# A change to a kernel

A Trainium2 kernel in raw Bass. Each change is traced through the code before it is run; then its result is given, and at the end why.

## The inputs

From the reference program:

~~~python
kernel_name = 'mk_recurrent_d1_jaxref_r8_f1a464'
_drawn_inputs = setup_inputs
def setup_inputs(seed: int=0):
    np.random.seed(seed)
    _w = jnp.asarray
    def _L0_attn_setup():
        import jax, jax.numpy as jnp
        import numpy as np
        HIDDEN = 256
        HEADS = 16
        HEAD_DIM = HIDDEN // HEADS
        NEG = -10000000000.0
        key = jax.random.key(seed)
        k1, k2, k3 = jax.random.split(key, 3)
        x = jax.random.normal(k1, (2, 256, HIDDEN), dtype=jnp.float32)
        w_qkv = jax.random.normal(k2, (HIDDEN, 3 * HIDDEN), dtype=jnp.float32) / np.sqrt(HIDDEN)
        w_out = jax.random.normal(k3, (HIDDEN, HIDDEN), dtype=jnp.float32) / np.sqrt(HIDDEN)
        return {'x': x, 'w_qkv': w_qkv, 'w_out': w_out}
    _L0_attn_in = _L0_attn_setup()
    def _L0_ffn_setup():
        import jax, jax.numpy as jnp
        import numpy as np
        N_BLOCKS = 6
        DIM = 256
        HIDDEN = 4 * DIM
        LN_EPS = 1e-05
        W_SCALE = 0.02
        def _block(x, w1, b1, w2, b2):
            h = jax.nn.gelu(jnp.einsum('bsd,hd->bsh', x, w1) + b1, approximate=False)
            return jnp.einsum('bsh,dh->bsd', h, w2) + b2 + x
        def _layernorm(x, g, b):
            mu = jnp.mean(x, axis=-1, keepdims=True)
            var = jnp.mean(jnp.square(x - mu), axis=-1, keepdims=True)
            return (x - mu) * jax.lax.rsqrt(var + LN_EPS) * g + b
        key = jax.random.key(seed)
        ks = jax.random.split(key, 4)
        x = jax.random.normal(ks[0], (4, 256, DIM), dtype=jnp.float32)
        W1 = jax.random.normal(ks[1], (N_BLOCKS, HIDDEN, DIM), dtype=jnp.float32) * W_SCALE
        B1 = jnp.zeros((N_BLOCKS, HIDDEN), dtype=jnp.float32)
        W2 = jax.random.normal(ks[2], (N_BLOCKS, DIM, HIDDEN), dtype=jnp.float32) * W_SCALE
        B2 = jnp.zeros((N_BLOCKS, DIM), dtype=jnp.float32)
        LN_G = jnp.ones((N_BLOCKS - 1, DIM), dtype=jnp.float32)
        LN_B = jnp.zeros((N_BLOCKS - 1, DIM), dtype=jnp.float32)
        return {'x': x, 'W1': W1, 'B1': B1, 'W2': W2, 'B2': B2, 'LN_G': LN_G, 'LN_B': LN_B}
    _L0_ffn_in = _L0_ffn_setup()
    _d = {'L0_attn_x': _L0_attn_in['x'], 'L0_attn_w_qkv': _L0_attn_in['w_qkv'], 'L0_attn_w_out': _L0_attn_in['w_out'], 'L0_ffn_W1': _L0_ffn_in['W1'], 'L0_ffn_B1': _L0_ffn_in['B1'], 'L0_ffn_W2': _L0_ffn_in['W2'], 'L0_ffn_B2': _L0_ffn_in['B2'], 'L0_ffn_LN_G': _L0_ffn_in['LN_G'], 'L0_ffn_LN_B': _L0_ffn_in['LN_B']}
    _x0 = _d['L0_attn_x']
    _d['L0_attn_x'] = jax.random.normal(jax.random.fold_in(jax.random.key(seed), 1), (4, 1024, 256), dtype=_x0.dtype)
    del _x0
    return _d
def setup_inputs(seed=0):
    import zlib
    import numpy as np
    out = dict(_drawn_inputs(seed))
    spreads = {'L0_ffn_B1': (0.0, 0.8),
     'L0_ffn_B2': (0.0, 0.363),
     'L0_ffn_LN_G': (1.0, 0.568),
     'L0_ffn_LN_B': (0.0, 0.443)}
    factors = {}
    for name, (base, spread) in spreads.items():
        noise = np.random.default_rng([zlib.crc32(name.encode()), seed]).standard_normal(out[name].shape)
        drawn = base * np.exp(spread * noise) if base else spread * noise
        out[name] = jnp.asarray(drawn.astype(out[name].dtype))
    for name, factor in factors.items():
        out[name] = (out[name] * factor).astype(out[name].dtype)
    return out
~~~

## The kernel

This version passes the check below. Parts that the changes do not touch are left out, as marked.

~~~python
from contextlib import ExitStack
import concourse.bass as bass
from concourse import mybir
F32 = mybir.dt.float32
F32R = mybir.dt.float32r
BF16 = mybir.dt.bfloat16
ALU = mybir.AluOpType
ACT = mybir.ActivationFunctionType
AX_X = mybir.AxisListType.X
P = 128
BATCH, SEQ, DIM = 4, 1024, 256
TOK = BATCH * SEQ
HEADS, HD = 16, 16
HALVES = DIM // P
GT = 512
TILES = GT // P
GROUPS = TOK // GT
PAIRS = GROUPS // 2
BLOCKS = 6
HID = 4 * DIM
CH = HID // P
EPS = 1e-5
HG = 4
QT = SEQ // P
BANK = 512
PARTS = 2
STACK = 3 * HD
ROWS = STACK + PARTS
SIDE = P // 2
SPARE = SIDE - STACK
PAIR = 2
N_GROUPS = BATCH * HG
AHEAD = 10
LOADS = 4
RELOADS = 3
PAIR_BUFS = 3
BLOCK = 2 * HD
NB = BANK // BLOCK
NEG = -1.0e30
class Bufs:
    def __init__(self, nc, ctx):
        self.nc, self.ctx = nc, ctx
    def sb(self, name, shape, dt=F32):
        return self.ctx.enter_context(self.nc.sbuf_tensor(name, shape, dt))
    def ps(self, name, shape, dt=F32):
        return self.ctx.enter_context(self.nc.psum_tensor(name, shape, dt))
    def sem(self, name):
        return self.ctx.enter_context(self.nc.semaphore(name))
def max_pieces():
    pieces = []
    for qt in range(QT):
        for half in range(1 + qt // HG):
            keys = min(P * (qt + 1) - BANK * half, BANK)
            columns = min(BANK // keys, PAIR)
            pieces += [(qt, half, c, columns, keys) for c in range(0, PAIR, columns)]
    return pieces
PIECES = max_pieces()
NP = len(PIECES)
TURN_AFTER = 4
STORES = 2 * PARTS * 16
def lay_out_stacks(sp, scratch, ones, n, laid):
    bt, hg = divmod(n, HG)
    for to, src, order in ((scratch["sq"], scratch["q"], (0, 0, 1)), (scratch["sk"], scratch["k"], (0, 1, 0))):
        for side in range(2):
            first = HG * HD * hg + PAIR * HD * side
            for r, part in enumerate(order):
                rows = src[first:first + PAIR * HD, part, SEQ * bt:SEQ * (bt + 1)].rearrange("(c d) n -> d c n", d=HD)
                sp.dma_start(to[n, SIDE * side + r * HD:SIDE * side + (r + 1) * HD, :, :], rows).then_inc(laid, 16)
    for name, first, rows in (("sk", STACK, SPARE), ("sq", STACK, SPARE), ("sk", SIDE + STACK, PARTS)):
        to = scratch[name][n, first:first + rows, :, :].rearrange("a c (t q) -> a (c t) q", q=P)
        sp.dma_start(to, ones[0:rows].broadcast_to([rows, PAIR * QT, P])).then_inc(laid, 16)
LAYING = 2 * 2 * 3 + 3
def load_stacks(sp, scratch, to_q, to_k, n, loaded):
    for to, src in ((to_q, scratch["sq"]), (to_k, scratch["sk"])):
        for side in range(2):
            rows = slice(SIDE * side, SIDE * side + ROWS)
            sp.dma_start(to[rows, :, :].bitcast(F32), src[n, rows, :, :]).then_inc(loaded, 16)
def reload_k(sp, scratch, to_k, n, loaded):
    rows = slice(0, SIDE + STACK)
    sp.dma_start(to_k[rows, :, :].bitcast(F32), scratch["sk"][n, rows, :, :]).then_inc(loaded, 16)
def reload_q(sp, scratch, to_q, n, loaded):
    for rows in (slice(0, SIDE + STACK), slice(SIDE + STACK, SIDE + ROWS)):
        sp.dma_start(to_q[rows, :, :].bitcast(F32), scratch["sq"][n, rows, :, :]).then_inc(loaded, 16)
def stack_views(tensors):
    return [t[:].rearrange("p (c n) -> p c n", n=SEQ) for t in tensors]
def load_values(sp, scratch, keep, bt):
    sp.dma_start(keep["vb"][(AHEAD + bt) % 2], scratch["v"][bt]).then_inc(keep["v_loaded"][bt % 2], 16)
def augment(nc, pool, keep, n):
    bt, hg = divmod(n, HG)
    pool.wait_ge(keep["v_loaded"][bt % 2], 16 * (bt // 2 + 1))
    values = keep["vb"][(AHEAD + bt) % 2][:, :, HG * HD * hg:HG * HD * (hg + 1)].rearrange("p t (h d) -> p t h d", d=HD)
    nc.gpsimd.tensor_copy(keep["va"][n % 2][:, :, :, 0:HD], values).then_inc(keep["v_ready"], 1)
class MaxSearch:
    def __init__(s, nc, b, scratch, keep):
# ... lines 95 to 97 left out
        s.causal, s.ident = keep["causal"], keep["ident"]
        s.unused = b.sb("x_unused", [P, 2, 2, BANK], BF16)
        s.mx = [b.sb(f"x_mx{u}", [P, 2, HG, QT]) for u in range(2)]
        s.nm = b.sb("x_nm", [P, PARTS, HG * QT])
# ... lines 102 to 113 left out
    def of_side(s, m, side):
        return s.apart[m % 2] if side and m < AHEAD else s.q[m % 2]
    def load(s, sp, m):
        if m >= 2:
            sp.wait_ge(s.done, s.at[m - 2, NP - 1] + 1)
        if m >= AHEAD:
            rows = slice(0, SIDE + STACK)
            sp.dma_start(s.q[m % 2][rows, :, :].bitcast(F32), s.scratch["sq"][m, rows, :, :]).then_inc(s.loaded[m % 2], 16)
            sp.dma_start(s.k[m % 2][rows, :, :].bitcast(F32), s.scratch["sk"][m, rows, :, :]).then_inc(s.loaded[m % 2], 16)
            return
        for side in range(2):
            rows = slice(SIDE * side, SIDE * side + STACK)
            sp.dma_start(s.of_side(m, side)[rows, :, :].bitcast(F32), s.scratch["sq"][m, rows, :, :]).then_inc(s.loaded[m % 2], 16)
            sp.dma_start(s.k[m % 2][rows, :, :].bitcast(F32), s.scratch["sk"][m, rows, :, :]).then_inc(s.loaded[m % 2], 16)
    def store(s, sp, m):
        sp.wait_ge(s.maxed, 2 * s.at[m, NP] + 2)
        for part in range(PARTS):
            for side in range(2):
                first = part * HG * QT + side * PAIR * QT
                row = SIDE * side + STACK + part
                to = s.scratch["sq"][m, row:row + 1, :, :].rearrange("a c (t q) -> a (c t) q", q=P)
                sp.dma_start(to, s.nmt[first:first + PAIR * QT, :]).then_inc(s.stored, 16)
    def pe_visit(s, pe, s_ps, v, whole):
        m, p = s.visits[v]
        if p == NP:
            pe.wait_ge(s.nm_ready, m + 1)
            pe.wait_ge(s.maxed, 2 * v)
            s.nc.tensor.transpose(s_ps[0:PARTS * HG * QT, 0, 0:P], s.nm[:].rearrange("p a m -> p (a m)"), s.ident[:]).then_inc(s.done, 1)
            return
        if p == 0:
            pe.wait_ge(s.loaded[m % 2], 16 * sum(LOADS if i < AHEAD else 2 for i in range(m % 2, m + 1, 2)))
        qt, half, first, columns, keys = PIECES[p]
        for c in range(columns):
            for side in range(2):
                if c == 0 and v:
                    pe.wait_ge(s.maxed, 2 * v - 1 + side)
                rows = slice(0, P) if whole else slice(SIDE * side, SIDE * side + STACK)
                i = s.nc.tensor.matmul(s_ps[:, side, c * keys:(c + 1) * keys], s.of_side(m, side)[rows, first + c, qt * P:(qt + 1) * P],
                                       s.k[m % 2][rows, first + c, half * BANK:half * BANK + keys], start=True, stop=True)
        i.then_inc(s.done, 1)
    def dve_visit(s, dve, s_ps, v):
        m, p = s.visits[v]
        dve.wait_ge(s.done, v + 1)
        if p == NP:
            if m:
                dve.wait_ge(s.stored, STORES * m)
            s.nc.vector.tensor_copy(s.nmt[:], s_ps[0:PARTS * HG * QT, 0, 0:P]).then_inc(s.maxed, 2)
            return
        qt, half, first, columns, keys = PIECES[p]
        mx = s.mx[m % 2]
        if qt // HG != half:
            s.nc.vector.reduce_max(mx[:, half, first::PAIR, qt], s_ps[:, :, 0:keys], AX_X).then_inc(s.maxed, 2)
        else:
            for side in range(2):
                for c in range(columns):
                    h = PAIR * side + first + c
                    i = s.nc.vector.tensor_tensor_reduce(s.unused[:, v % 2, side, c * keys:(c + 1) * keys], s_ps[:, side, c * keys:(c + 1) * keys],
                                                         s.causal[:, BANK - keys:BANK], 1.0, NEG, ALU.add, ALU.max, mx[:, half, h:h + 1, qt])
                i.then_inc(s.maxed, 1)
        if m and p < 3:
            s.dve_negate(dve, m - 1, p)
    def dve_negate(s, dve, m, step):
        mx, nc = s.mx[m % 2], s.nc
        flat = mx[:, 0, :, :].rearrange("p h t -> p (h t)")
        if step == 0:
            dve.wait_ge(s.maxed, 2 * s.at[m, NP - 1] + 2)
            nc.vector.tensor_tensor(mx[:, 0, :, QT // 2:QT], mx[:, 0, :, QT // 2:QT], mx[:, 1, :, QT // 2:QT], ALU.max).then_inc(s.chain, 1)
        elif step == 1:
            dve.wait_ge(s.chain, 2 * m + 1)
            nc.vector.tensor_scalar(s.nm[:, 0, :].bitcast(F32R), flat, -1.0, None, ALU.mult).then_inc(s.chain, 1)
        else:
            dve.wait_ge(s.chain, 2 * m + 2)
            nc.vector.scalar_tensor_tensor(s.nm[:, 1, :].bitcast(F32R), flat, -1.0, s.nm[:, 0, :], ALU.mult, ALU.subtract).then_inc(s.nm_ready, 1)
def weight_piece(sp, keep, w1t, w2t, i, g, loaded):
    w1v = w1t.rearrange("i (c p) h -> i p c h", p=P)
    sp.dma_start(keep["raw1"][g % 2], w1v[i][:, :, P * g:P * (g + 1)]).then_inc(loaded[g % 2], 16)
    sp.dma_start(keep["raw2"][g % 2], w2t[i, P * g:P * (g + 1), :]).then_inc(loaded[g % 2], 16)
def split_piece(nc, dve, keep, par, g, high, high_count):
    cols = slice(P * g, P * (g + 1))
    w1h, w1l, w2h, w2l = (keep[n][par] for n in ("w1h", "w1l", "w2h", "w2l"))
    raw1, raw2 = keep["raw1"][g % 2], keep["raw2"][g % 2]
    nc.vector.tensor_copy(w1h[:, :, cols], raw1)
    nc.vector.tensor_copy(w2h[:, g, :], raw2).then_inc(high, 1)
    dve.wait_ge(high, high_count)
    nc.vector.tensor_tensor(w1l[:, :, cols], raw1, w1h[:, :, cols].bitcast(F32), ALU.subtract)
    return nc.vector.tensor_tensor(w2l[:, g, :], raw2, w2h[:, g, :].bitcast(F32), ALU.subtract)
def part_tile(keep, u, m):
    v = m % 2
    return keep["mq" if m < 2 else "mk"][u][:, PARTS * GT * v:PARTS * GT * (v + 1)].rearrange("p (a n) -> p a n", a=PARTS)
def store_part(sp, scratch, keep, g, m):
    rows = scratch["q" if m < 2 else "k"][P * (m % 2):P * (m % 2) + P]
    sp.dma_start(rows[:, :, GT * g:GT * (g + 1)], part_tile(keep, g % 2, m).bitcast(F32)).then_inc(keep["part_stored"][g % 2][m], 16)
def project(nc, x, wqkv, w1t, w2t, scratch, keep):
    xres, ident = keep["xres"], keep["ident"]
    with ExitStack() as ctx:
# ... lines 209 to 238 left out
            def load_x(g):
                sp.dma_start(xres[:, TILES * g:TILES * (g + 1), :], xg[g]).then_inc(x_loaded[g], 16)
# ... lines 241 to 247 left out
            def store_values(g):
                first = TILES * (g % 2)
                sp.dma_start(scratch["v"][g // 2, :, first:first + TILES, :], vout[g % 2][:]).then_inc(v_stored[g % 2], 16)
# ... lines 251 to 264 left out
        def _(pool):
# ... lines 266 to 272 left out
            pool.wait_ge(half_ready, 2)
            diagonal = keep["causal"][:, BANK - P:BANK]
            nc.gpsimd.affine_select(out=diagonal, in_=diagonal, compare_op=ALU.is_ge, fill=NEG,
                                    base=0, pattern=[[-1, P]], channel_multiplier=1).then_inc(half_ready, 1)
            for u in range(2):
                nc.gpsimd.memset(keep["va"][u][:, :, :, HD:2 * HD], 1.0)
            for g in range(GROUPS):
                pool.wait_ge(var_ready, g + 1)
# ... lines 281 to 283 left out
            def statistics(g):
                u = g % 2
                dve.wait_ge(x_loaded[g], 16)
                for j in range(TILES):
                    i = nc.vector.bn_stats(stats[u][:, j, :], xres[:, TILES * g + j, :])
                i.then_inc(stats_done, 1)
                dve.wait_ge(stats_done, g + 1)
                for j in range(TILES):
                    i = nc.vector.bn_aggr(mv[u][:, j, :], stats[u][:, j, :])
                i.then_inc(mean_done, 1)
                dve.wait_ge(mean_done, g + 1)
                nc.vector.tensor_scalar(var[u][:], mv[u][:, :, 1], EPS, None, ALU.add).then_inc(var_ready, 1)
            def norm(g):
                u = g % 2
                dve.wait_ge(rstd_ready, g + 1)
                for j in range(TILES):
                    i = nc.vector.tensor_scalar(xres[:, TILES * g + j, :], xres[:, TILES * g + j, :], mv[u][:, j, 0:1],
                                                rstd[u][:, j:j + 1], ALU.subtract, ALU.mult)
                i.then_inc(normed, 1)
            def low(g):
                dve.wait_ge(high_done, g + 1)
                if g >= 2:
                    dve.wait_ge(v_done, g - 1)
                nc.vector.tensor_tensor(gtl[g % 2][:], tr_ps[:], gth[g % 2][:].bitcast(F32), ALU.subtract).then_inc(low_done, 1)
            def split_low(g, m):
                to = part[g % 2][m]
                dve.wait_ge(part0_done, 4 * g + m + 1)
                nc.vector.scalar_tensor_tensor(to[:, 1, :], qk_ps[m][:], 0.25 if m < 2 else 1.0,
                                               to[:, 0, :].bitcast(F32), ALU.mult, ALU.subtract).then_inc(part1_done, 1)
# ... lines 313 to 334 left out
        def _(act):
            def high(g):
                act.wait_ge(transposed, g + 1)
                if g >= 2:
                    act.wait_ge(v_done, g - 1)
                nc.scalar.activation(gth[g % 2][:], tr_ps[:], ACT.Copy).then_inc(high_done, 1)
            def part0(g, m):
                act.wait_ge(qk_done, 4 * g + m + 1)
                if g >= 2:
                    act.wait_ge(part_stored[g % 2][m], 16 * (g // 2))
                nc.scalar.activation(part[g % 2][m][:, 0, :], qk_ps[m][:], ACT.Copy,
                                     scale=0.25 if m < 2 else 1.0).then_inc(part0_done, 1)
            high(0)
            for g in range(GROUPS):
# ... lines 349 to 357 left out
                nc.scalar.activation(vout[g % 2][:], v_ps[:], ACT.Copy).then_inc(v_copied, 1)
        @block.tensor
        def _(pe):
            pe.wait_ge(ident_ready, 2)
            def transpose(g):
                pe.wait_ge(normed, g + 1)
                if g:
                    pe.wait_ge(low_done, g)
                for c in range(HALVES):
                    for j in range(TILES):
                        i = nc.tensor.transpose(tr_ps[:, c, j * P:(j + 1) * P], xres[:, TILES * g + j, c * P:(c + 1) * P], ident[:])
                i.then_inc(transposed, 1)
            transpose(0)
            pe.wait_ge(w_split, 1)
            for g in range(GROUPS):
                u = g % 2
                pe.wait_ge(low_done, g + 1)
                for m in range(4):
# ... lines 376 to 380 left out
                    for c in range(HALVES):
                        for w, t in ((wh, gth), (wh, gtl), (wl, gth)):
                            i = nc.tensor.matmul(qk_ps[m][:], w[:, c, cols], t[u][:, c, :],
                                                 start=(c == 0 and w is wh and t is gth),
                                                 stop=(c == HALVES - 1 and w is wl))
# ... lines 386 to 388 left out
                for j in range(TILES):
                    for c in range(HALVES):
                        for t, w in ((gth, wh), (gth, wl), (gtl, wh)):
                            first = c == 0 and t is gth and w is wh
                            i = nc.tensor.matmul(v_ps[:, j, :], t[u][:, c, j * P:(j + 1) * P],
                                                 w[:, c, 2 * DIM:3 * DIM], start=(first and j % 2 == 0),
                                                 stop=(c == HALVES - 1 and t is gtl), skip_group_check=True)
                i.then_inc(v_done, 1)
def mlp(nc, w1t, w2t, b1, b2, ln_g, ln_b, scratch, keep, search):
# ... lines 398 to 400 left out
    SLOTS = BLOCKS * GROUPS
    CHUNKS = CH * SLOTS
    LAST = GROUPS * (BLOCKS - 1)
    NORMED = LAST
    with ExitStack() as ctx:
# ... lines 406 to 421 left out
        tr_ps = b.ps("m_tr_ps", [P, HALVES, GT])
        s_ps = b.ps("m_s_ps", [P, 2, BANK])
        raw_loaded = [b.sem(f"m_raw_loaded{u}") for u in range(2)]
        bias_loaded = [b.sem(f"m_bias_loaded{u}") for u in range(2)]
# ... lines 426 to 434 left out
        VISITS = search.at[AHEAD, 0]
        FROM = 3
        AT = {}
# ... lines 438 to 440 left out
        SLOT_OF = {v: n // CH for n, visits in AT.items() for v in visits}
# ... lines 442 to 445 left out
            def load_bias(i):
                sp.dma_start(b1s[i % 2][:], b1[i]).then_inc(bias_loaded[i % 2], 16)
                sp.dma_start(b2s[i % 2][:, 0, :], b2[i:i + 1, :].broadcast_to([P, DIM])).then_inc(bias_loaded[i % 2], 16)
            def load_ln(i):
                sp.dma_start(lng[i % 2][:, 0, :], ln_g[i:i + 1, :].broadcast_to([P, DIM])).then_inc(ln_loaded[i % 2], 16)
                sp.dma_start(lnb[i % 2][:, 0, :], ln_b[i:i + 1, :].broadcast_to([P, DIM])).then_inc(ln_loaded[i % 2], 16)
# ... lines 452 to 518 left out
            def high(t):
                act.wait_ge(transposed, t + 1)
                nc.scalar.activation(xth[t % 2][:], tr_ps[:], ACT.Copy).then_inc(xth_done, 1)
            def half_tanh(t):
                act.wait_ge(b2_added, t + 1)
                if t == LAST:
                    act.wait_ge(w_split, LAST)
                else:
                    act.wait_ge(gated, t - LAST)
                xx = xres[:, TILES * (t % GROUPS):TILES * (t % GROUPS) + TILES, :]
                nc.scalar.activation(keep["tanh"], xx, ACT.Tanh, scale=0.5).then_inc(tanh_done, 1)
# ... lines 530 to 540 left out
                    act.wait_ge(w2_done, 2 * (n - 3))
                nc.scalar.activation(hidh[n % 4][:], h_ps[n % 2][:], ACT.Gelu, bias=b1s[i % 2][:, k:k + 1]).then_inc(gelu_done, 1)
                if k == 3 and t + 1 < SLOTS:
                    high(t + 1)
                if k == 4 and t > LAST:
                    half_tanh(t - 1)
        @block.vector
        def _(dve):
            def low_x(t):
                dve.wait_ge(xth_done, t + 1)
                nc.vector.tensor_tensor(xtl[t % 2][:], tr_ps[:], xth[t % 2][:].bitcast(F32), ALU.subtract).then_inc(xtl_done, 1)
            def add_y(t, half):
                dve.wait_ge(w2_done, 2 * (CH * t + CH - 1) + 1 + half)
                xx = xres[:, TILES * (t % GROUPS) + 2 * half:TILES * (t % GROUPS) + 2 * half + 2, :]
                nc.vector.tensor_tensor(xx, y_ps[:, 2 * half:2 * half + 2, :], xx, ALU.add).then_inc(y_added, 1)
            def epilogue(t, k):
                xx = xres[:, TILES * (t % GROUPS):TILES * (t % GROUPS) + TILES, :]
                if k == 0:
                    add_y(t, 0)
                    add_y(t, 1)
                if t >= NORMED:
                    if k == 5:
                        dve.wait_ge(tanh_done, t - LAST + 1)
                        nc.vector.scalar_tensor_tensor(xx, keep["tanh"], 1.0, xx, ALU.add, ALU.mult).then_inc(gated, 1)
                    return
                if k == 2:
                    dve.wait_ge(b2_added, t + 1)
                    for j in range(TILES):
                        i = nc.vector.bn_stats(stats[:, j, :], xx[:, j, :])
                    i.then_inc(stats_done, 1)
                elif k == 3:
                    dve.wait_ge(stats_done, t + 1)
                    for j in range(TILES):
                        i = nc.vector.bn_aggr(mv[:, j, :], stats[:, j, :])
                    i.then_inc(mean_done, 1)
                elif k == 4:
                    dve.wait_ge(mean_done, t + 1)
                    nc.vector.tensor_scalar(var[:], mv[:, :, 1], EPS, None, ALU.add).then_inc(var_ready, 1)
                elif k == 5:
                    par = t // GROUPS % 2
                    if t % GROUPS == 0:
                        dve.wait_ge(ln_loaded[par], 32 * (t // (2 * GROUPS) + 1))
                    for j in range(TILES):
                        i = nc.vector.scalar_tensor_tensor(xx[:, j, :], xx[:, j, :], mv[:, j, 0:1], lng[par][:, 0, :], ALU.subtract, ALU.mult)
                    i.then_inc(scaled, 1)
                elif k == 6:
                    par = t // GROUPS % 2
                    dve.wait_ge(scaled, t + 1)
                    dve.wait_ge(rstd_ready, t + 1)
                    for j in range(TILES):
                        i = nc.vector.scalar_tensor_tensor(xx[:, j, :], xx[:, j, :], rstd[:, j:j + 1], lnb[par][:, 0, :], ALU.mult, ALU.add)
                    i.then_inc(x_ready, 1)
            low_x(0)
            for n in range(CHUNKS):
                t, k = divmod(n, CH)
                i, g = divmod(t, GROUPS)
                dve.wait_ge(gelu_done, n + 1)
                if n >= 4:
                    dve.wait_ge(w2_done, 2 * (n - 3))
                nc.vector.tensor_tensor(hidl[n % 4][:], hid[n % 2][:], hidh[n % 4][:].bitcast(F32), ALU.subtract).then_inc(low_done, 1)
                if k == 3 and t + 1 < SLOTS:
                    low_x(t + 1)
                if t:
                    epilogue(t - 1, k)
                if k == 7 and t < LAST:
                    dve.wait_ge(raw_loaded[g % 2], 32 * (t // 2 + 1))
                    split_piece(nc, dve, keep, (i + 1) % 2, g, w_high, t + 1).then_inc(w_split, 1)
                for v in AT.get(n, ()):
                    search.dve_visit(dve, s_ps, v)
            epilogue(SLOTS - 1, 0)
        @block.tensor
        def _(pe):
            def turn(t):
                if t >= GROUPS:
                    pe.wait_ge(x_ready, t - GROUPS + 1)
                if t:
                    pe.wait_ge(xtl_done, t)
                g = t % GROUPS
                for c in range(HALVES):
                    for j in range(TILES):
                        i = nc.tensor.transpose(tr_ps[:, c, j * P:(j + 1) * P], xres[:, TILES * g + j, c * P:(c + 1) * P], ident[:])
                i.then_inc(transposed, 1)
            def up(n):
                t, k = divmod(n, CH)
                i, g = divmod(t, GROUPS)
                if k == 0:
                    pe.wait_ge(xtl_done, t + 1)
                    if g == 0 and i:
                        pe.wait_ge(w_split, GROUPS * i)
                if n >= 2:
                    pe.wait_ge(gelu_done, n - 1)
                for c in range(HALVES):
                    for w, x in ((w1h, xth), (w1h, xtl), (w1l, xth)):
                        m = nc.tensor.matmul(h_ps[n % 2][:], w[i % 2][:, c, k * P:(k + 1) * P], x[t % 2][:, c, :],
                                             start=(c == 0 and w is w1h and x is xth), stop=(c == HALVES - 1 and w is w1l))
                m.then_inc(w1_done, 1)
            def down(n):
                t, k = divmod(n, CH)
                par = t // GROUPS % 2
                pe.wait_ge(low_done, n + 1)
                for j in range(TILES):
                    if k == 0 and t and j % 2 == 0:
                        pe.wait_ge(y_added, 2 * t - 1 + j // 2)
                    for h, w in ((hidh, w2h), (hidh, w2l), (hidl, w2h)):
                        m = nc.tensor.matmul(y_ps[:, j, :], h[n % 4][:, j * P:(j + 1) * P], w[par][:, k, :],
                                             start=(k == 0 and j % 2 == 0 and h is hidh and w is w2h),
                                             stop=(k == CH - 1 and h is hidl), skip_group_check=True)
                    if j % 2:
                        m.then_inc(w2_done, 1)
            turn(0)
            for n in range(CHUNKS + 2):
                if n < CHUNKS:
                    up(n)
                if n % CH == 2 and n // CH + 1 < SLOTS:
                    turn(n // CH + 1)
                if n >= 2:
                    down(n - 2)
                for v in AT.get(n, ()):
                    search.pe_visit(pe, s_ps, v, True)
def attention_steps():
    def part(kt, col=0):
        half = kt // HG
        return half, kt, P * kt, BANK * (half + 1), col
    def far(kt):
        return 1, kt, BANK, 2 * BANK, 0
    return [[part(0)], [part(1), part(3, BANK - P)], [far(0)], [part(2), part(6, BANK // 2)],
            [far(1)], [far(2)], [far(3)], [part(4)], [part(5), part(7, BANK - P)]]
STEPS = attention_steps()
NS = len(STEPS)
FOURS = 3
NU = 2 * NS
LAST_STEP = [FOURS, NS - 1]
DIAGONALS = [[col for half, kt, lo, _, col in parts if P * kt == lo] for parts in STEPS]
SELECTS = sum(len(d) for d in DIAGONALS)
LAST_KEYS = (2, 7)
BUFS = 3
LATE = 2
ALL = NS * N_GROUPS
N_TILES = TOK // P
GATE_AT = 2 * NS
def copied_at(n, half):
    return NS * n + LAST_STEP[half] + LATE
def output_schedule():
    stages, tiles = {}, {}
    def stage(at, n, half, name):
        stages.setdefault(at, []).append((n, half, name))
    for n in range(N_GROUPS):
        last = n == N_GROUPS - 1
        for half in range(2):
            at = copied_at(n, half)
            stage(at + 1, n, half, "norm")
            if n % 2:
                high = 2 if last else 10 if half else 4
                stage(at + 2, n, half, "join")
                stage(at + high, n, half, "high")
                stage(at + high + (2 if last and half else 1), n, half, "low")
    for i in range(N_TILES):
        batch, k = divmod(i, QT)
        if batch < BATCH - 1:
            group, window = HG * (batch + 1) + k // 3, k % 3
            at, bank = NS * group + copied_at(0, 0) + 2 * (window + 1), ("o", window // 2)
        else:
            at, bank = copied_at(N_GROUPS - 1, 1) + 3 + k // 2, ("s", k % 2)
        tiles.setdefault(at, []).append((i, bank))
    return stages, tiles
STAGES_AT, TILES_AT = output_schedule()
def tiles_until(bank, at):
    return max((i + 1 for t, tiles in TILES_AT.items() for i, to in tiles if t < at and to == bank), default=0)
END = max(TILES_AT) + 5
def attend(nc, x, wout, out, scratch, keep, search):
    xres = keep["xres"]
    VISITS = range(search.at[AHEAD, 0], len(search.visits))
    AT = {}
    for v in VISITS:
        AT.setdefault((NS * (N_GROUPS - 2) - 2) * (v - VISITS[0]) // len(VISITS), []).append(v)
    with ExitStack() as ctx:
        b = Bufs(nc, ctx)
        qs, ks = stack_views(keep["sq"]), stack_views(keep["sk"])
        va = keep["va"]
        prob = [b.sb(f"a_prob{u}", [P, HG, BANK]) for u in range(BUFS)]
        turned = [b.sb(f"a_turned{half}", [P, NB, BLOCK]) for half in range(2)]
        inv = [b.sb(f"a_inv{half}", [P, NB, 1]) for half in range(2)]
        packed = [b.sb(f"a_packed{half}", [P, NB, BLOCK]) for half in range(2)]
        on = [b.sb(f"a_on{half}", [P, BANK]) for half in range(2)]
        onh = [b.sb(f"a_onh{half}", [P, HALVES, BANK], F32R) for half in range(2)]
        onl = [b.sb(f"a_onl{half}", [P, HALVES, BANK], F32R) for half in range(2)]
        wo_raw = b.sb("a_wo_raw", [P, HALVES, DIM])
        woh, wol = b.sb("a_woh", [P, HALVES, DIM], F32R), b.sb("a_wol", [P, HALVES, DIM], F32R)
        xt = [b.sb(f"a_xt{c}", [P, 2, DIM]) for c in range(PAIR_BUFS)]
        res = [b.sb(f"a_res{c}", [P, 2, DIM]) for c in range(PAIR_BUFS)]
        tanh = b.sb("a_tanh", [P, TILES, DIM])
        st_ps = [b.ps(f"a_st_ps{u}", [P, 2, BANK]) for u in range(2)]
        s_ps = b.ps("a_s_ps", [P, 2, BANK])
        o_ps = [b.ps(f"a_o_ps{u}", [P, BANK]) for u in range(2)]
        st_done, exp_done, masked, av_done = b.sem("a_st_done"), b.sem("a_exp_done"), b.sem("a_masked"), b.sem("a_av_done")
        o_copied = b.sem("a_o_copied")
        inverted, pack_done, joined, high_done, normed = b.sem("a_inverted"), b.sem("a_pack_done"), b.sem("a_joined"), b.sem("a_high_done"), b.sem("a_normed")
        wo_loaded, wo_high, wo_split = b.sem("a_wo_loaded"), b.sem("a_wo_high"), b.sem("a_wo_split")
        tanh_done, gated = b.sem("a_tanh_done"), b.sem("a_gated")
        proj_done, mixed, added = b.sem("a_proj_done"), b.sem("a_mixed"), b.sem("a_added")
        x_loaded = [b.sem(f"a_x_loaded{c}") for c in range(PAIR_BUFS)]
        stored = [b.sem(f"a_stored{c}") for c in range(PAIR_BUFS)]
        def tile_ps(bank):
            kind, u = bank
            return o_ps[u][:, 0:DIM] if kind == "o" else s_ps[:, u, 0:DIM]
        block = ctx.enter_context(nc.Block())
        @block.sync
        def _(sp):
            def load_x(p):
                c = p % PAIR_BUFS
                if p >= PAIR_BUFS:
                    sp.wait_ge(added, 2 * (p - PAIR_BUFS) + 2)
                sp.dma_start(xt[c][:], x[2 * P * p:2 * P * (p + 1), :].rearrange("(t p) d -> p t d", p=P)).then_inc(x_loaded[c], 16)
            def store(p):
                c = p % PAIR_BUFS
                sp.wait_ge(added, 2 * p + 2)
                sp.dma_start(out[2 * P * p:2 * P * (p + 1), :].rearrange("(t p) d -> p t d", p=P), res[c][:]).then_inc(stored[c], 16)
            for j in range(HG):
                for g in range(2):
                    rows = wout.rearrange("(c p) n -> p c n", p=P)[HG * HD * g + HD * j:HG * HD * g + HD * (j + 1), :, :]
                    sp.dma_start(wo_raw[BLOCK * j + HD * g:BLOCK * j + HD * (g + 1), :, :], rows).then_inc(wo_loaded, 16)
            for p in range(PAIR_BUFS):
                load_x(p)
            load_values(sp, scratch, keep, 1)
            searched = []
            for at in range(END):
                n, step = divmod(at, NS)
                for v in AT.get(at - 1, ()):
                    m, p = search.visits[v]
                    if p == NP:
                        search.store(sp, m)
                    if p == NP - 1 and m + 2 < N_GROUPS:
                        searched.append(m + 2)
                if step in (FOURS, NS - 2) and searched:
                    search.load(sp, searched.pop(0))
                if step in (0, 1) and n and n + 1 < N_GROUPS:
                    loaded = keep["qk_loaded"][(n + 1) % 2]
                    if step == 0:
                        sp.wait_ge(st_done, NU * n)
                        reload_k(sp, scratch, ks[(n + 1) % 2], n + 1, loaded)
                    else:
                        sp.wait_ge(search.stored, STORES * (n + 2))
                        reload_q(sp, scratch, qs[(n + 1) % 2], n + 1, loaded)
                if step == 3 and n:
                    bt = n // HG + 1
                    if n % HG == 0 and 2 <= bt < BATCH:
                        sp.wait_ge(keep["v_ready"], n)
                        load_values(sp, scratch, keep, bt)
                for i, _ in TILES_AT.get(at - 3, ()):
                    if i % 2:
                        store(i // 2)
                        if i // 2 + PAIR_BUFS < N_TILES // 2:
                            load_x(i // 2 + PAIR_BUFS)
            for c in range(PAIR_BUFS):
                sp.wait_ge(stored[c], 16 * len(range(c, N_TILES // 2, PAIR_BUFS)))
        @block.gpsimd
        def _(pool):
            def high(n, half):
                pool.wait_ge(joined, n // 2 * 2 + half + 1)
                if n >= HG:
                    pool.wait_ge(proj_done, QT * (n // HG - 1) + TILES * (half + 1))
                nc.gpsimd.tensor_copy(onh[half][:, n % HG // 2, :], on[half][:]).then_inc(high_done, 1)
            for at in range(END):
                n, step = divmod(at, NS)
                for i, col in enumerate(DIAGONALS[step] if at < ALL else ()):
                    if i == 0:
                        pool.wait_ge(exp_done, NU * n + 2 * step + 2)
                    diag = prob[at % BUFS][:, :, col:col + P]
                    nc.gpsimd.affine_select(out=diag, in_=diag, compare_op=ALU.is_ge, fill=0.0, base=0,
                                            pattern=[[0, HG], [1, P]], channel_multiplier=-1).then_inc(masked, 1)
                if step == 5 and n and n + 1 < N_GROUPS:
                    pool.wait_ge(av_done, NS * n)
                    augment(nc, pool, keep, n + 1)
                for n, half, name in STAGES_AT.get(at, ()):
                    if name == "high" and (n, half) != (N_GROUPS - 1, 1):
                        high(n, half)
                for i, _ in TILES_AT.get(at - 1, ()):
                    c, t = i // 2 % PAIR_BUFS, i % 2
                    pool.wait_ge(mixed, i + 1)
                    pool.wait_ge(x_loaded[c], 16 * (i // 2 // PAIR_BUFS + 1))
                    nc.gpsimd.tensor_tensor(res[c][:, t, :], res[c][:, t, :], xt[c][:, t, :], ALU.add).then_inc(added, 1)
        @block.scalar
        def _(act):
            act.preload_act_table(ACT.Exp)
            for at in range(ALL):
                n, step = divmod(at, NS)
                for u in range(2):
                    act.wait_ge(st_done, NU * n + 2 * step + u + 1)
                    if u == 0 and at >= BUFS:
                        act.wait_ge(av_done, at - BUFS + 1)
                    by_side = prob[at % BUFS][:].rearrange("p (s c) n -> p s c n", s=2)
                    if step == FOURS:
                        to, scores = by_side[:, :, :, BANK // 2 * u:BANK // 2 * (u + 1)], st_ps[u][:].rearrange("p s (c n) -> p s c n", c=PAIR)
                    else:
                        to, scores = by_side[:, :, u, :], st_ps[u][:]
                    nc.scalar.activation(to, scores, ACT.Exp).then_inc(exp_done, 1)
                if at == GATE_AT:
                    nc.scalar.activation(tanh[:], xres[:, N_TILES - TILES:N_TILES, :], ACT.Tanh, scale=0.5).then_inc(tanh_done, 1)
            act.wait_ge(joined, N_GROUPS)
            act.wait_ge(proj_done, N_TILES - QT)
            nc.scalar.activation(onh[1][:, 1, :], on[1][:], ACT.Copy).then_inc(high_done, 1)
        @block.vector
        def _(dve):
            def turn_o(n, half):
                dve.wait_ge(av_done, NS * n + LAST_STEP[half] + 1)
                nc.vector.transpose(turned[half][:].rearrange("p c r -> p (c r)"), o_ps[half][:]).then_inc(o_copied, 1)
            def normalise(n, half):
                count = 2 * n + half + 1
                dve.wait_ge(o_copied, count)
                nc.vector.reciprocal(inv[half][:], turned[half][:, :, HD:HD + 1]).then_inc(inverted, 1)
                dve.wait_ge(inverted, count)
                nc.vector.tensor_tensor(packed[half][:, :, HD * (n % 2):HD * (n % 2 + 1)], turned[half][:, :, 0:HD],
                                        inv[half][:].broadcast_to([P, NB, HD]), ALU.mult).then_inc(pack_done, 1)
            def join(n, half):
                dve.wait_ge(pack_done, 2 * n + half + 1)
                nc.vector.transpose(on[half][:], packed[half][:].rearrange("p c r -> p (c r)")).then_inc(joined, 1)
            def low(n, half):
                fh = n % HG // 2
                dve.wait_ge(high_done, n // 2 * 2 + half + 1)
                nc.vector.tensor_tensor(onl[half][:, fh, :], on[half][:], onh[half][:, fh, :].bitcast(F32), ALU.subtract).then_inc(normed, 1)
            def mix(i, bank):
                c, t = i // 2 % PAIR_BUFS, i % 2
                dve.wait_ge(proj_done, i + 1)
                if i // 2 >= PAIR_BUFS:
                    dve.wait_ge(stored[c], 16 * (i // 2 // PAIR_BUFS))
                if i == N_TILES - TILES:
                    dve.wait_ge(gated, 1)
                nc.vector.scalar_tensor_tensor(res[c][:, t, :], tile_ps(bank), 0.5, xres[:, i, :], ALU.mult, ALU.mult).then_inc(mixed, 1)
            for at in range(END):
                for v in AT.get(at, ()):
                    search.dve_visit(dve, s_ps, v)
                    if v == VISITS[-2]:
                        for step in range(3):
                            search.dve_negate(dve, N_GROUPS - 1, step)
                for half in range(2):
                    n, left = divmod(at - LATE - LAST_STEP[half], NS)
                    if left == 0 and 0 <= n < N_GROUPS:
                        turn_o(n, half)
                for n, half, name in STAGES_AT.get(at, ()):
                    if name == "norm":
                        normalise(n, half)
                    if name == "join":
                        join(n, half)
                    if name == "low":
                        low(n, half)
                for i, bank in TILES_AT.get(at, ()):
                    mix(i, bank)
                if at == GATE_AT:
                    dve.wait_ge(wo_loaded, 16 * 2 * HG)
                    nc.vector.tensor_copy(woh[:], wo_raw[:]).then_inc(wo_high, 1)
                if at == GATE_AT + 1:
                    dve.wait_ge(wo_high, 1)
                    nc.vector.tensor_tensor(wol[:], wo_raw[:], woh[:].bitcast(F32), ALU.subtract).then_inc(wo_split, 1)
                if at == GATE_AT + 2:
                    last = xres[:, N_TILES - TILES:N_TILES, :]
                    dve.wait_ge(tanh_done, 1)
                    nc.vector.scalar_tensor_tensor(last, tanh[:], 1.0, last, ALU.add, ALU.mult).then_inc(gated, 1)
        @block.tensor
        def _(pe):
            def scores(n, step, u):
                U = NU * n + 2 * step + u
                if U == NU * n:
                    pe.wait_ge(keep["qk_loaded"][n % 2], 16 * (LOADS + RELOADS * (n // 2)))
                if U >= 2:
                    pe.wait_ge(exp_done, U - 1)
                four = step == FOURS
                for _, kt, lo, hi, col in STEPS[step][u:u + 1] if four else STEPS[step]:
                    for c in range(PAIR) if four else (u,):
                        for side in range(2):
                            rows = slice(SIDE * side, SIDE * side + ROWS)
                            first = BANK // 2 * c if four else col
                            i = nc.tensor.matmul(st_ps[u][:, side, first:first + hi - lo], ks[n % 2][rows, c, kt * P:(kt + 1) * P],
                                                 qs[n % 2][rows, c, lo:hi], start=True, stop=True)
                i.then_inc(st_done, 1)
            def values(at):
                n, step = divmod(at, NS)
                now = at + LATE
                if DIAGONALS[step]:
                    pe.wait_ge(masked, SELECTS * n + sum(len(d) for d in DIAGONALS[:step + 1]))
                else:
                    pe.wait_ge(exp_done, NU * n + 2 * step + 2)
                if step == 0:
                    pe.wait_ge(keep["v_ready"], n + 1)
                for half, kt, lo, hi, col in STEPS[step]:
                    if kt == 0 and n:
                        pe.wait_ge(o_copied, 2 * n + half - 1)
                        if tiles_until(("o", half), now):
                            pe.wait_ge(mixed, tiles_until(("o", half), now))
                    last = LAST_KEYS[half]
                    for j in range(HG):
                        i = nc.tensor.matmul(o_ps[half][2 * HD * j:2 * HD * (j + 1), lo - BANK * half:hi - BANK * half], va[n % 2][:, kt, j, :],
                                             prob[at % BUFS][:, j, col:col + hi - lo], start=(kt == 0), stop=(kt == last), skip_group_check=True)
                i.then_inc(av_done, 1)
            def project_tile(i, bank, at):
                half, j = i % QT // TILES, i % TILES
                if j == 0:
                    pe.wait_ge(normed, HG * (i // QT) + HG - 1 + half)
                if i == 0:
                    pe.wait_ge(wo_split, 1)
                kind, u = bank
                if kind == "o":
                    pe.wait_ge(o_copied, 2 * ((at - copied_at(0, 0)) // NS) + u + 1)
                else:
                    pe.wait_ge(search.maxed, 2 * len(search.visits))
                before = max((k for tiles in TILES_AT.values() for k, to in tiles if k < i and to == bank), default=None)
                if before is not None:
                    pe.wait_ge(mixed, before + 1)
                for c in range(HALVES):
                    for t, w in ((onh, woh), (onh, wol), (onl, woh)):
                        m = nc.tensor.matmul(tile_ps(bank), t[half][:, c, P * j:P * (j + 1)], w[:, c, :],
                                             start=(c == 0 and t is onh and w is woh), stop=(c == HALVES - 1 and t is onl))
                m.then_inc(proj_done, 1)
            for at in range(END):
                n, step = divmod(at, NS)
                if at < ALL:
                    scores(n, step, 0)
                visits = AT.get(at, ())
                for v in visits[0:1]:
                    search.pe_visit(pe, s_ps, v, False)
                if at < ALL:
                    scores(n, step, 1)
                if 0 <= at - LATE < ALL:
                    values(at - LATE)
                for v in visits[1:]:
                    search.pe_visit(pe, s_ps, v, False)
                for i, bank in TILES_AT.get(at, ()):
                    project_tile(i, bank, at)
def gated_block(nc, x, wqkv, wout, w1t, b1, w2t, b2, ln_g, ln_b, out):
    scratch = {
        "q": nc.dram_tensor("q_parts", [DIM, PARTS, TOK], F32, kind="Internal").ap(),
        "k": nc.dram_tensor("k_parts", [DIM, PARTS, TOK], F32, kind="Internal").ap(),
        "v": nc.dram_tensor("values", [BATCH, P, QT, DIM], F32, kind="Internal").ap(),
        "sq": nc.dram_tensor("q_stacks", [N_GROUPS, P, PAIR, SEQ], F32, kind="Internal").ap(),
        "sk": nc.dram_tensor("k_stacks", [N_GROUPS, P, PAIR, SEQ], F32, kind="Internal").ap(),
    }
    with ExitStack() as ctx:
        b = Bufs(nc, ctx)
        apart = [b.sb(f"apart{u}", [P, PAIR * SEQ], F32R) for u in range(2)]
        shared = [b.sb(f"shared{n}", [P, HALVES * HID], F32R) for n in range(4)]
        keep = {
            "ident": b.sb("ident", [P, P]), "mhalf": b.sb("mhalf", [P, TILES]), "causal": b.sb("causal", [P, BANK]),
            "ones": b.sb("ones", [SPARE, 1, P]),
            "sq": shared[0:2], "sk": shared[2:4],
            "mq": [b.sb(f"mq{u}", [P, PAIR * SEQ], F32R) for u in range(2)],
            "mk": [b.sb(f"mk{u}", [P, PAIR * SEQ], F32R) for u in range(2)],
            "vb": [v[:].rearrange("p (t n) -> p t n", n=DIM).bitcast(F32) for v in apart],
            "va": [b.sb(f"va{u}", [P, QT, HG, 2 * HD]) for u in range(2)],
            "xres": b.sb("xres", [P, TOK // P, DIM]),
            "qk_loaded": [b.sem(f"qk_loaded{u}") for u in range(2)], "ones_loaded": b.sem("ones_loaded"),
            "v_loaded": [b.sem(f"v_loaded{u}") for u in range(2)], "laid": b.sem("laid"), "v_ready": b.sem("v_ready"),
            "part_stored": [[b.sem(f"part_stored{u}{m}") for m in range(4)] for u in range(2)],
        }
        search = MaxSearch(nc, b, scratch, keep)
        with ExitStack() as inner:
            b = Bufs(nc, inner)
            keep |= {
                "w1h": [shared[0][:].rearrange("p (c n) -> p c n", c=HALVES), b.sb("w1h1", [P, HALVES, HID], F32R)],
                "w1l": [shared[1][:].rearrange("p (c n) -> p c n", c=HALVES), b.sb("w1l1", [P, HALVES, HID], F32R)],
                "w2h": [shared[2][:].rearrange("p (c n) -> p c n", c=CH), b.sb("w2h1", [P, CH, DIM], F32R)],
                "w2l": [shared[3][:].rearrange("p (c n) -> p c n", c=CH), b.sb("w2l1", [P, CH, DIM], F32R)],
            }
            raw = b.sb("raw", [P, TILES, DIM])
            keep |= {
                "tanh": raw[:],
                "raw1": [raw[:, u, :].rearrange("p (c n) -> p c n", c=HALVES) for u in range(2)],
                "raw2": [raw[:, 2 + u, :] for u in range(2)],
            }
            project(nc, x, wqkv, w1t, w2t, scratch, keep)
            search.apart = stack_views(apart)
            mlp(nc, w1t, w2t, b1, b2, ln_g, ln_b, scratch, keep, search)
        attend(nc, x, wout, out, scratch, keep, search)
def kernel(L0_attn_x, L0_attn_w_qkv, L0_attn_w_out, L0_ffn_W1, L0_ffn_B1, L0_ffn_W2, L0_ffn_B2, L0_ffn_LN_G, L0_ffn_LN_B):
    import numpy as np
    import concourse.bacc as bacc
    from concourse.bass_utils import run_bass_kernel_spmd
    nc = bacc.Bacc("TRN2", target_bir_lowering=False, num_devices=1)
    arrays = {
        "x": np.asarray(L0_attn_x).reshape(TOK, DIM),
        "w_qkv": np.asarray(L0_attn_w_qkv),
        "w_out": np.asarray(L0_attn_w_out),
        "w1t": np.asarray(L0_ffn_W1).transpose(0, 2, 1),
        "b1": np.asarray(L0_ffn_B1).reshape(BLOCKS, CH, P).transpose(0, 2, 1),
        "w2t": np.asarray(L0_ffn_W2).transpose(0, 2, 1),
        "b2": np.asarray(L0_ffn_B2),
        "ln_g": np.asarray(L0_ffn_LN_G),
        "ln_b": np.asarray(L0_ffn_LN_B),
    }
    arrays = {k: np.ascontiguousarray(v) for k, v in arrays.items()}
    args = [nc.dram_tensor(k, v.shape, mybir.dt.from_np(v.dtype), kind="ExternalInput").ap() for k, v in arrays.items()]
    out = nc.dram_tensor("out", [TOK, DIM], F32, kind="ExternalOutput").ap()
    gated_block(nc, *args, out)
    r = run_bass_kernel_spmd(nc, [arrays], core_ids=[0])
    return r.results[0]["out"].reshape(BATCH, SEQ, DIM)
~~~

## The check

Each version is built for the chip and then run in the instruction-level simulator with its race detector on. The run must end, and the outputs must be finite and agree with the reference within bounds. A version can fail by a data race, a semaphore race, a deadlock, NaN or inf, wrong values, a read of memory that it has not written, or a refusal by the build. The simulator fills memory that was never written with NaN and refuses most reads of bytes that still belong to an earlier tile.

## Change 1, to the kernel above

~~~diff
--- before.py
+++ after.py
@@ -928,7 +928,7 @@
                             pe.wait_ge(mixed, tiles_until(("o", half), now))
                     last = LAST_KEYS[half]
                     for j in range(HG):
-                        i = nc.tensor.matmul(o_ps[half][2 * HD * j:2 * HD * (j + 1), lo - BANK * half:hi - BANK * half], va[n % 2][:, kt, j, :],
+                        i = nc.tensor.matmul(o_ps[half][BLOCK * j:BLOCK * j + HD + 1, lo - BANK * half:hi - BANK * half], va[n % 2][:, kt, j, 0:HD + 1],
                                              prob[at % BUFS][:, j, col:col + hi - lo], start=(kt == 0), stop=(kt == last), skip_group_check=True)
                 i.then_inc(av_done, 1)
             def project_tile(i, bank, at):
~~~

### Trace

1. The diff has one hunk, in `values(at)` on the tensor queue. The output rows shrink from `2 * HD * j : 2 * HD * (j + 1)` (32 rows) to `BLOCK * j : BLOCK * j + HD + 1` (17 rows). The stationary operand shrinks from `va[n % 2][:, kt, j, :]` (32 columns) to columns `0:HD + 1` (17). `prob`, start/stop, banks `o_ps[0..1]` and `av_done` are untouched.

2. Shapes. BLOCK = 2 * HD = 32, so j = 0..3 gives rows 0-16, 32-48, 64-80, 96-112. The stationary operand is [128, 17] and the output has 17 partitions, so they agree. Start partitions 0/32/64/96 are the same as before and are legal column tile positions. The moving operand has up to 512 columns, one bank. The `va` free slice of 17 fp32 values is contiguous and element-aligned.

3. Are the needed values still produced? `augment` writes columns `0:HD`, and the memset writes 1.0 in `HD:2 * HD`. Column 16 is a ones column, so row 32j+16 holds the probability sum. `normalise` reads `turned[half][:, :, HD:HD + 1]` and `turned[half][:, :, 0:HD]`, that is, columns 0..16 of each block. Arithmetic on values needs only the 17 rows.

4. Who else reads the bank? `turn_o`: `nc.vector.transpose(turned[half][:].rearrange("p c r -> p (c r)"), o_ps[half][:])`. It reads `o_ps[half][:]`, all 128 partitions by 512 columns. Rows 17-31, 49-63, 81-95 and 113-127 are included. Before the change the 32-row matmuls wrote each of them; after it, no values matmul does.

5. Does anything else write those rows? The other writer of these banks is `project_tile`, through `tile_ps(("o", u))` = `o_ps[u][:, 0:DIM]`, all 128 partitions but only columns 0-255. Its first `at` for batch 0: i = 0, group = 4, NS = 9, `copied_at(0, 0)` = 0 + 3 + 2 = 5, so at = 36 + 5 + 2 = 43. The first `turn_o(0, 0)` is at at = LATE + FOURS = 5. It therefore comes before every projection tile, and columns 256-511 of the spare rows are never written by `attend`.

6. Could earlier tensors on the same physical PSUM have left data there? The PSUM of `project` and `mlp` is released by their ExitStacks. `mlp` shows `tr_ps` of [P, 2, 512] (2 banks), `s_ps` (2 banks), and by their use `h_ps` (2 banks of [P, GT]) and `y_ps` of [P, 4, 256] (2 banks): 8 banks in all. `attend` takes `st_ps` 4 banks, `s_ps` 2, `o_ps` 2: also 8. So the `o_ps` banks overlie banks that `mlp` used. On silicon old finite data would be there. The check, however, refuses most reads of bytes that still belong to an earlier tile, so allocation under a new name does not by itself make those bytes readable.

7. Would stale values even matter if read? The 32×32 block transpose moves row 32j+r, column 32c+k to partition 32j+k, column 32c+r. Spare rows r = 17..31 land in `turned[..., 17:32]`. `normalise` reads only r up to 16. No stale value reaches `packed` or the output. The wrong-values outcome is thus excluded; the question stays with the read itself, which covers the full bank and happens before the consumer discards anything.

8. Does the hardware's per-quadrant has_written behaviour write the spare rows? The Trainium skill's PSUM page states that on the inactive partitions of a written quadrant the bit is set and the data is left untouched. So the bit does not supply bytes: rows 17-31 keep whatever was there. Later accumulation is also affected only through bits: `project_tile` begins with `start=(c == 0 and t is onh and w is woh)`, which overwrites, so those bits cause no wrong sum.

9. Accumulation for the 17 rows. For half 0, kt = 0 writes columns 0-511 with start=True; kt = 1 covers 128-511, kt = 3 covers 384-511, kt = 2 covers 256-511 with stop. Each j sits in its own quadrant, so its start clears only its own quadrant's bits. This is as before and closes.

10. Ordering. `av_done` is still raised on the last j of the last part, matmuls complete in program order, and `dve.wait_ge(av_done, NS * n + LAST_STEP[half] + 1)` reads 4 at n = 0, half = 0. `o_copied` and `mixed` waits still guard the bank. No count changed, so neither a deadlock nor a new race follows.

11. Weighing. Shapes, semaphores and consumed values hold. The certain fault is the first `turn_o(0, 0)`: it reads 15 rows in each of four quadrants of `o_ps[0]` that nothing under that tensor has written. This occurs on every schedule and before any output is produced. A NaN outcome would need the simulator to let the read through, and the transposed garbage is then dropped by `normalise`. The forecast is a refused read of unwritten or foreign bytes.

Verdict before the run: it reads memory that it has not written, or goes out of bounds (chance of passing: 6 in 100).

### Result

The version read memory that it had not written, or went out of bounds.

~~~text
RuntimeError: Attempt to read data for psum tensor a_o_ps0 (id: 15) accessed memory that's potentially conflicting with
  - m_s_ps (line 46, 
~~~

## Trying a fix

Step 4 found this fault: the refused read is of `a_o_ps0`, that is `o_ps[0]`, by `turn_o`; `m_s_ps` is the earlier owner of step 6. The message is cut after `line 46,`. The repair must write the spare rows once, before the 17-row matmuls.

~~~diff
--- before.py
+++ after.py
@@ -734,5 +734,5 @@
         o_ps = [b.ps(f"a_o_ps{u}", [P, BANK]) for u in range(2)]
         st_done, exp_done, masked, av_done = b.sem("a_st_done"), b.sem("a_exp_done"), b.sem("a_masked"), b.sem("a_av_done")
-        o_copied = b.sem("a_o_copied")
+        o_copied, cleared = b.sem("a_o_copied"), b.sem("a_cleared")
         inverted, pack_done, joined, high_done, normed = b.sem("a_inverted"), b.sem("a_pack_done"), b.sem("a_joined"), b.sem("a_high_done"), b.sem("a_normed")
         wo_loaded, wo_high, wo_split = b.sem("a_wo_loaded"), b.sem("a_wo_high"), b.sem("a_wo_split")
@@ -867,4 +867,6 @@
                     dve.wait_ge(gated, 1)
                 nc.vector.scalar_tensor_tensor(res[c][:, t, :], tile_ps(bank), 0.5, xres[:, i, :], ALU.mult, ALU.mult).then_inc(mixed, 1)
+            for u in range(2):
+                nc.vector.memset(o_ps[u][:], 0.0).then_inc(cleared, 1)
             for at in range(END):
                 for v in AT.get(at, ()):
@@ -922,4 +924,6 @@
                 if step == 0:
                     pe.wait_ge(keep["v_ready"], n + 1)
+                    if at == 0:
+                        pe.wait_ge(cleared, 2)
                 for half, kt, lo, hi, col in STEPS[step]:
                     if kt == 0 and n:
~~~

Both `o_ps` banks are zeroed in full, so every row that `turn_o` reads has been written. The first `values` waits for `cleared` at 2, and `turn_o` follows through `av_done`, so the writes are ordered. The `memset` calls wait for nothing, so no deadlock arises, and `start=(kt == 0)` overwrites the zeros. The remaining risks are one more semaphore and the simulator's handling of spare rows under a partial write, both small. Chance of passing: 90 in 100.

The patched version passed the check.

The run confirms that the read is defined once the banks are zeroed; the patched version was not run on a chip. The patch removes the refused read and keeps the 17-row matmuls. It changes no value that reaches the output, since `normalise` discards the spare rows with or without the zeros, so it satisfies the check and mends no result. The spare rows need only be written before the first `turn_o` on their bank; the `memset` has to come before the matmuls because it also covers the rows that they write. Waiting for `cleared` at 2 orders slightly more than needed: `o_ps[1]` is first written at step 2, by `far(0)`, so the first matmul on `o_ps[0]` needs only the first `memset`.

## Why change 1 failed

The rule comes from the check: most reads of bytes that still belong to an earlier tensor are refused, even where the consumer discards them. In the passing kernel the 32-column `va` operand wrote every row, the spare ones with copies of the ones column's sum.

On a chip, by the Trainium skill's PSUM page, rows outside the output keep their data, and those leftovers never reach the output, so only the checker objects.

The trace in hindsight. Steps 4 and 5 decided it: the transpose reads all 128 rows, and the first projection tile comes at 43, after the first `turn_o` at 5. Step 6 rested partly on the shapes of `h_ps` and `y_ps`, whose lines are left out; the message bears out the overlap with an `mlp` tensor. Step 7's finding that the spare rows are discarded stands, by `HD:HD + 1` and `0:HD`. The result settles that the simulator refuses the read, and the patched version shows that one write of the spare rows is enough.

To carry over. When a matmul's output is narrowed to the rows that are used, check every later instruction that reads any of the dropped rows, even if it discards them: the rows dropped may have had no other writer under that name.
